# Filler matmuls on the tensor engine at the idle points of the mixing, projection and gather phases

A Trainium2 kernel in raw Bass, reviewed for correctness before it was run.

## The reference

~~~python
import numpy as np
import jax
import jax.numpy as jnp
def _softmax(x, axis=-1):
    return jax.nn.softmax(x, axis=axis)
def _gelu(x):
    return jax.nn.gelu(x, approximate=True)
def _silu(x):
    return jax.nn.silu(x)
def _sigmoid(x):
    return jax.nn.sigmoid(x)
def _layernorm(x, axis=-1, eps=1e-05):
    m = jnp.mean(x, axis=axis, keepdims=True)
    v = jnp.var(x, axis=axis, keepdims=True)
    return (x - m) / jnp.sqrt(v + eps)
def _scatter_add(tgt, idx, src, axis=0):
    return tgt.at[idx].add(src)
def _segment_sum(src, seg, n):
    return jax.ops.segment_sum(src, seg, n)
kernel_name = 'mk_adj_ffn_d2_adj_r2_936846'
def setup_inputs(seed: int=0):
    np.random.seed(seed)
    _w = jnp.asarray
    def _rec_inputs():
        import jax
        import jax.numpy as jnp
        _gk = jax.random.key(seed)
        x = -0.0005207 + 1.001 * jax.random.normal(jax.random.fold_in(_gk, 1), (4096, 128), jnp.float32)
        _w = (1.0 + jnp.arange(4096, dtype=jnp.float32)) ** (-0.5)
        _w = _w / _w.mean()
        _pij = jnp.clip(0.000488281 * _w[:, None] * _w[None, :], 0.0, 1.0)
        _a = jax.random.uniform(jax.random.fold_in(_gk, 2), (4096, 4096)) < _pij
        adj = _a.astype(jnp.int32)
        return (x, adj)
    x, adj = _rec_inputs()
    def _L0_gnn_setup():
        import jax, jax.numpy as jnp
        import numpy as np
        N, D, H = (4096, 128, 128)
        KEEP_RATIO = 0.5
        TEMP = 1.0
        COS_EPS = 0.0001
        NEG = -9000000000000000.0
        def _cos_normalize(x):
            n = jnp.linalg.norm(x, axis=-1, keepdims=True)
            return x / jnp.maximum(n, COS_EPS)
        key = jax.random.key(seed)
        k1, k2, k3, k4 = jax.random.split(key, 4)
        features = jax.random.normal(k1, (N, D), dtype=jnp.float32)
        adj = jax.random.randint(k2, (N, N), 0, 2, dtype=jnp.int32)
        Wq = jax.random.normal(k3, (H, D), dtype=jnp.float32) * 0.001
        Wk = jax.random.normal(k4, (H, D), dtype=jnp.float32) * 0.001
        return {'features': features, 'adj': adj, 'Wq': Wq, 'Wk': Wk}
    _L0_gnn_all = _L0_gnn_setup()
    _L0_gnn_in = {k: v for k, v in _L0_gnn_all.items() if k in ('Wq', 'Wk')}
    del _L0_gnn_all
    def _L0_ffn_setup():
        import math
        import jax, jax.numpy as jnp
        import numpy as np
        CAPACITY_FACTOR = 1.25
        TOP_K = 2
        LN_EPS = 1e-05
        def _layer_norm(x, gamma, beta):
            mu = jnp.mean(x, axis=-1, keepdims=True)
            var = jnp.var(x, axis=-1, keepdims=True)
            return (x - mu) * jax.lax.rsqrt(var + LN_EPS) * gamma + beta
        key = jax.random.key(seed)
        ks = jax.random.split(key, 4)
        B, S, D, F, E = (8, 2048, 128, 256, 8)
        x = jax.random.normal(ks[0], (B, S, D), dtype=jnp.float32)
        Wr = jax.random.normal(ks[1], (D, E), dtype=jnp.float32) / np.sqrt(D)
        br = jnp.zeros((E,), jnp.float32)
        W1 = jax.random.normal(ks[2], (E, D, F), dtype=jnp.float32) / np.sqrt(D)
        b1 = jnp.zeros((E, F), jnp.float32)
        W2 = jax.random.normal(ks[3], (E, F, D), dtype=jnp.float32) / np.sqrt(F)
        b2 = jnp.zeros((E, D), jnp.float32)
        gamma = jnp.ones((D,), jnp.float32)
        beta = jnp.zeros((D,), jnp.float32)
        return {'x': x, 'Wr': Wr, 'br': br, 'W1': W1, 'b1': b1, 'W2': W2, 'b2': b2, 'gamma': gamma, 'beta': beta}
    _L0_ffn_all = _L0_ffn_setup()
    _L0_ffn_in = {k: v for k, v in _L0_ffn_all.items() if k in ('Wr', 'br', 'W1', 'b1', 'W2', 'b2', 'gamma', 'beta')}
    del _L0_ffn_all
    def _L1_gnn_setup():
        import jax, jax.numpy as jnp
        import numpy as np
        N, D_IN, D_OUT = (5000, 128, 128)
        key = jax.random.key(seed)
        k1, k2, k3, k4 = jax.random.split(key, 4)
        def xavier(k, shape, gain=1.414):
            fan_in, fan_out = (shape[0], shape[1])
            bound = gain * np.sqrt(6.0 / (fan_in + fan_out))
            return jax.random.uniform(k, shape, jnp.float32, -bound, bound)
        return {'input': jax.random.normal(k1, (N, D_IN), jnp.float32), 'adj': jax.random.randint(k2, (N, N), 0, 2, jnp.int32), 'M': N, 'W': xavier(k3, (D_IN, D_OUT)), 'b': jnp.zeros((D_OUT,), jnp.float32), 'a': xavier(k4, (D_OUT, 1))}
    _L1_gnn_all = _L1_gnn_setup()
    _L1_gnn_in = {k: v for k, v in _L1_gnn_all.items() if k in ('W', 'b', 'a')}
    del _L1_gnn_all
    def _L1_ffn_setup():
        import jax, jax.numpy as jnp
        import numpy as np
        B, S, D, E, H, K = (4, 2048, 128, 8, 256, 2)
        key = jax.random.key(seed)
        ks = jax.random.split(key, 6)
        x = jax.random.normal(ks[0], (B, S, D), jnp.float32)
        Wg = jax.random.normal(ks[1], (D, E), jnp.float32) * 0.02
        bg = jnp.zeros((E,), jnp.float32)
        W1 = jax.random.normal(ks[2], (E, D, H), jnp.float32) * 0.02
        b1 = jnp.zeros((E, H), jnp.float32)
        W2 = jax.random.normal(ks[3], (E, H, D), jnp.float32) * 0.02
        b2 = jnp.zeros((E, D), jnp.float32)
        return {'x': x, 'Wg': Wg, 'bg': bg, 'W1': W1, 'b1': b1, 'W2': W2, 'b2': b2}
    _L1_ffn_all = _L1_ffn_setup()
    _L1_ffn_in = {k: v for k, v in _L1_ffn_all.items() if k in ('Wg', 'bg', 'W1', 'b1', 'W2', 'b2')}
    del _L1_ffn_all
    return {'x': x, 'adj': adj, 'L0_gnn_Wq': _L0_gnn_in['Wq'], 'L0_gnn_Wk': _L0_gnn_in['Wk'], 'L0_ffn_Wr': _L0_ffn_in['Wr'], 'L0_ffn_br': _L0_ffn_in['br'], 'L0_ffn_W1': _L0_ffn_in['W1'], 'L0_ffn_b1': _L0_ffn_in['b1'], 'L0_ffn_W2': _L0_ffn_in['W2'], 'L0_ffn_b2': _L0_ffn_in['b2'], 'L0_ffn_gamma': _L0_ffn_in['gamma'], 'L0_ffn_beta': _L0_ffn_in['beta'], 'L1_gnn_W': _L1_gnn_in['W'], 'L1_gnn_b': _L1_gnn_in['b'], 'L1_gnn_a': _L1_gnn_in['a'], 'L1_ffn_Wg': _L1_ffn_in['Wg'], 'L1_ffn_bg': _L1_ffn_in['bg'], 'L1_ffn_W1': _L1_ffn_in['W1'], 'L1_ffn_b1': _L1_ffn_in['b1'], 'L1_ffn_W2': _L1_ffn_in['W2'], 'L1_ffn_b2': _L1_ffn_in['b2']}
def reference(x, adj, L0_gnn_Wq, L0_gnn_Wk, L0_ffn_Wr, L0_ffn_br, L0_ffn_W1, L0_ffn_b1, L0_ffn_W2, L0_ffn_b2, L0_ffn_gamma, L0_ffn_beta, L1_gnn_W, L1_gnn_b, L1_gnn_a, L1_ffn_Wg, L1_ffn_bg, L1_ffn_W1, L1_ffn_b1, L1_ffn_W2, L1_ffn_b2):
    import jax
    import jax.numpy as jnp
    def _L0_gnn_ref(features, adj, Wq, Wk):
        import jax, jax.numpy as jnp
        import numpy as np
        N, D, H = (4096, 128, 128)
        KEEP_RATIO = 0.5
        TEMP = 1.0
        COS_EPS = 0.0001
        NEG = -9000000000000000.0
        def _cos_normalize(x):
            n = jnp.linalg.norm(x, axis=-1, keepdims=True)
            return x / jnp.maximum(n, COS_EPS)
        Qn = _cos_normalize(features @ Wq.T)
        Kn = _cos_normalize(features @ Wk.T)
        raw_att = Kn @ Qn.T
        att = jnp.where(adj > 0, raw_att, NEG) * TEMP
        att = jax.nn.softmax(att, axis=1)
        prop_fea = att @ features
        adj_mask = (jnp.sum(adj, axis=1) > 0).astype(features.dtype)[:, None]
        prop_fea = adj_mask * prop_fea + (1.0 - adj_mask) * features
        return (1.0 - KEEP_RATIO) * prop_fea + KEEP_RATIO * features
    def _L0_ffn_ref(x, Wr, br, W1, b1, W2, b2, gamma, beta):
        import math
        import jax, jax.numpy as jnp
        import numpy as np
        CAPACITY_FACTOR = 1.25
        TOP_K = 2
        LN_EPS = 1e-05
        def _layer_norm(x, gamma, beta):
            mu = jnp.mean(x, axis=-1, keepdims=True)
            var = jnp.var(x, axis=-1, keepdims=True)
            return (x - mu) * jax.lax.rsqrt(var + LN_EPS) * gamma + beta
        B, S, D = x.shape
        E = Wr.shape[1]
        N = B * S
        K = TOP_K
        logits = jnp.mean(x, axis=1) @ Wr + br
        routing_weights = jax.nn.softmax(logits, axis=-1)
        capacity = float(math.ceil(N * CAPACITY_FACTOR / E))
        expected_loads = routing_weights.sum(axis=0) * (N / B)
        scale = jnp.where(expected_loads > capacity, capacity / expected_loads, 1.0)
        routing_weights = jax.nn.softmax(routing_weights * scale, axis=-1)
        rw_tok = jnp.broadcast_to(routing_weights[:, None, :], (B, S, E)).reshape(N, E)
        top_w, top_i = jax.lax.top_k(rw_tok, K)
        top_w = jax.nn.softmax(top_w, axis=-1)
        xf = x.reshape(N, D)
        h = jax.nn.gelu(jnp.einsum('nd,edf->enf', xf, W1) + b1[:, None, :], approximate=False)
        y = jnp.einsum('enf,efd->end', h, W2) + b2[:, None, :]
        w_dense = jnp.zeros((N, E), x.dtype).at[jnp.arange(N)[:, None], top_i].add(top_w)
        out = jnp.einsum('ne,end->nd', w_dense, y).reshape(B, S, D)
        out = _layer_norm(out + x, gamma, beta)
        return out
    def _L1_gnn_ref(input, adj, M, W, b, a):
        import jax, jax.numpy as jnp
        import numpy as np
        N, D_IN, D_OUT = (5000, 128, 128)
        h = jnp.tanh(input @ W + b)
        inp = input @ W
        e = (h @ a)[:, 0]
        valid = jnp.sum(h, axis=1) != 0
        mask = (adj[:M] > 0) & valid[None, :]
        neg = jnp.asarray(-1e+30, h.dtype)
        scores = jnp.where(mask, e[None, :], neg)
        m = jnp.max(scores, axis=1, keepdims=True)
        w = jnp.where(mask, jnp.exp(scores - m), 0.0)
        denom = jnp.sum(w, axis=1, keepdims=True)
        att = w / jnp.maximum(denom, 1e-30)
        return att @ inp
    def _L1_ffn_ref(x, Wg, bg, W1, b1, W2, b2):
        import jax, jax.numpy as jnp
        import numpy as np
        B, S, D, E, H, K = (4, 2048, 128, 8, 256, 2)
        Bv, Sv, Dv = x.shape
        gate_scores = x @ Wg + bg
        _, idx = jax.lax.top_k(gate_scores, K)
        mask = jax.nn.one_hot(idx, E, dtype=x.dtype).sum(axis=-2)
        xf = x.reshape(-1, Dv)
        mf = mask.reshape(-1, E)
        h = jax.nn.gelu(jnp.einsum('td,edh->teh', xf, W1) + b1[None], approximate=False)
        y = jnp.einsum('teh,ehd->ted', h, W2) + b2[None]
        out = jnp.einsum('ted,te->td', y, mf)
        return out.reshape(Bv, Sv, Dv)
    x = x + _L0_gnn_ref(_layernorm(x, axis=-1), adj, L0_gnn_Wq, L0_gnn_Wk)
    x = x + _L0_ffn_ref(_layernorm(x, axis=-1)[None], L0_ffn_Wr, L0_ffn_br, L0_ffn_W1, L0_ffn_b1, L0_ffn_W2, L0_ffn_b2, L0_ffn_gamma, L0_ffn_beta)[0]
    x = x + _L1_gnn_ref(_layernorm(x, axis=-1), adj, 4096, L1_gnn_W, L1_gnn_b, L1_gnn_a)
    x = x + _L1_ffn_ref(_layernorm(x, axis=-1)[None], L1_ffn_Wg, L1_ffn_bg, L1_ffn_W1, L1_ffn_b1, L1_ffn_W2, L1_ffn_b2)[0]
    return x
_drawn_inputs = setup_inputs
def setup_inputs(seed=0):
    import zlib
    import numpy as np
    out = dict(_drawn_inputs(seed))
    spreads = {'L0_ffn_br': (0.0, 0.1),
     'L0_ffn_b1': (0.0, 0.427),
     'L0_ffn_b2': (0.0, 0.318),
     'L0_ffn_gamma': (1.0, 0.2),
     'L0_ffn_beta': (0.0, 0.1),
     'L1_gnn_b': (0.0, 0.762),
     'L1_ffn_bg': (0.0, 0.1),
     'L1_ffn_b1': (0.0, 0.8),
     'L1_ffn_b2': (0.0, 0.1)}
    factors = {'L0_gnn_Wq': 5.365,
     'L0_gnn_Wk': 5.389,
     'L0_ffn_Wr': 8.0,
     'L1_ffn_W1': 3.021,
     'L1_ffn_W2': 2.744}
    for name, (base, spread) in spreads.items():
        noise = np.random.default_rng([zlib.crc32(name.encode()), seed]).standard_normal(out[name].shape)
        drawn = base * np.exp(spread * noise) if base else spread * noise
        out[name] = jnp.asarray(drawn.astype(out[name].dtype))
    for name, factor in factors.items():
        out[name] = (out[name] * factor).astype(out[name].dtype)
    return out
~~~

## The kernel before

This version passed the check below.

Parts that the change does not touch are left out, as marked.

~~~python
import math
from contextlib import ExitStack
import numpy as np
import concourse.bass as bass
from concourse import mybir
F32 = mybir.dt.float32
F32R = mybir.dt.float32r
F16 = mybir.dt.float16
BF16 = mybir.dt.bfloat16
I32 = mybir.dt.int32
U32 = mybir.dt.uint32
F8 = mybir.dt.float8e4
ALU = mybir.AluOpType
ACT = mybir.ActivationFunctionType
AX = mybir.AxisListType
P = 128
N = 4096
D = 128
TILES = N // P
SUB = 4
GROUP = SUB * P
GROUPS = N // GROUP
PAIRS = TILES // 2
E = 8
F = 256
FH = F // P
LN_EPS = 1e-5
QK_SCALE = 64.0
V_SCALE = 16.0
ROW = D + 4
ROUTED_STEPS = (2 * (N - GROUP) + E * (2 * P - 1)) // (2 * P)
SLOTS = 2
LAST = GROUPS - 1
def tiles_known_full(chunks):
    return -(-(2 * GROUP * chunks - E * (2 * P - 1)) // (2 * P))
TABLE_CHUNKS = (3, 4, 5, 6, 7)
KNOWN = [0] + [tiles_known_full(c) for c in TABLE_CHUNKS[:-1]] + [ROUTED_STEPS]
FIRST, LOADED = KNOWN[3:5]
REST = ROUTED_STEPS - LOADED
MOST_TILES = N // (2 * P)
LEVEL = 16.0
MOST_LEVELS = 900
SUM_SCALE = 4096.0
PART_SCALE = 2048.0
SKIP = 65536.0
EXPERT_WIDTH = 2 * F + D + FH
# ... lines 47 to 82 left out
def row(ap, t):
    return ap[:, bass.ds(t, 1), :].rearrange("p a d -> p (a d)")
def group_of(ap, g):
    return ap[:, bass.ds(g * SUB, SUB), :].rearrange("p s d -> p (s d)")
def pipelined(eng, count, stages, slots=2):
# ... lines 88 to 100 left out
def prepare(nc, io, sb, ps):
    with ExitStack() as ctx:
        small = lambda name, shape, dt=F32: ctx.enter_context(nc.sbuf_tensor(name, shape, dt))
        sb["spent"] = []
        def sem(name):
            sb["spent"].append(ctx.enter_context(nc.semaphore(name)))
            return sb["spent"][-1]
        RING = 4
# ... lines 109 to 152 left out
        with nc.Block() as block:
# ... lines 154 to 169 left out
            def _(pool):
                nc.gpsimd.memset(sb["ident"][:, :], 0.0).then_inc(ident_ready, 1)
                pool.wait_ge(ident_ready, 1)
                nc.gpsimd.affine_select(out=sb["ident"][:, :], in_=sb["ident"][:, :], compare_op=ALU.not_equal,
# ... lines 174 to 180 left out
                pool.wait_ge(ident_ready, 6)
                nc.gpsimd.tensor_copy(sb["turn"][:, 0:D - 1], sb["ident"][:, 0:D - 1]).then_inc(ident_ready, 1)
                nc.gpsimd.tensor_copy(sb["turn"][:, D:D + 1], sb["ident"][:, D - 1:D]).then_inc(ident_ready, 1)
                nc.gpsimd.tensor_scalar(sb["turn"][:, D - 1:D], sb["ident"][:, D - 1:D], 1.0, None, ALU.subtract)\
                    .then_inc(ident_ready, 1)
# ... lines 186 to 273 left out
            def _(pe):
# ... lines 275 to 292 left out
                pe.wait_ge(centred, 2)
                nc.tensor.matmul(ps[:, 7, 0:E], mean_of[:, :], sb["wr"][:, :], start=True, stop=True).then_inc(router_mean, 1)
                pipelined(pe, GROUPS, [(2, project), (0, turn_features)], slots=RING)
                pe.wait_ge(centred, 3)
# ... lines 297 to 306 left out
def attend(nc, io, sb, ps):
    with ExitStack() as ctx:
        buf = lambda name, shape, dt=F32: ctx.enter_context(nc.sbuf_tensor(name, shape, dt))
        spent_before, sb["spent"] = sb["spent"], []
        def sem(name):
            sb["spent"].append(ctx.enter_context(nc.semaphore(name)))
            return sb["spent"][-1]
        LOADS = 4
        RING = 4
        W = 2 * GROUP
        STEPS = GROUPS * PAIRS
        BLANKS = E * N // (STEPS // 4)
        TAIL_ROWS = 2 * P * ROUTED_STEPS
        TAIL = 5 * P
        TURN_STEP = 1
        ENDING = 29
# ... lines 323 to 332 left out
        SUM_BANK, ROW_BANK = 4, 6
# ... lines 334 to 349 left out
        with nc.Block() as block:
            @block.sync
            def _(sp):
                for k in range(STEPS):
# ... lines 354 to 368 left out
                    if jp == PAIRS - 4:
                        if c:
                            sp.wait_ge(rows_done, c)
                        for r, rows in enumerate((io["x"].rearrange("(g s p) d -> p g s d", p=P, s=SUB), io["feat"])):
                            sp.dma_start(x_feat[:, r, :, :], rows[:, c, :, :]).then_inc(rows_landed, 16)
                sp.wait_ge(blank_out, 16 * (STEPS // 4 + TAIL_ROWS // TAIL))
            @block.gpsimd
# ... lines 376 to 532 left out
def mix_and_project(nc, io, sb, ps):
    with ExitStack() as ctx:
        buf = lambda name, shape, dt=F32: ctx.enter_context(nc.sbuf_tensor(name, shape, dt))
        sem = lambda name: ctx.enter_context(nc.semaphore(name))
        RING = 4
        x1 = tiles_of(sb["x1"][:, :, :])
        xn = sb["xn"]
        e, valid = sb["e"][:, :], sb["valid"][:, :]
        xT_hi, xT_lo = buf("xT1_hi", [P, RING, GROUP], F32R), buf("xT1_lo", [P, RING, GROUP], F32R)
# ... lines 542 to 551 left out
        columns = Carver(w1_all[:, :, :].rearrange("p e f -> p (e f)"))
        xT, tT = columns.take(SLOTS, GROUP), columns.take(SLOTS, GROUP)
        later = Carver(w2_all[:, :, :, :].rearrange("p e f d -> p (e f d)"))
        w, w_last, mean_of, before32 = (later.take(P) for _ in range(4))
# ... lines 556 to 566 left out
        DOWN_BANK, UP_BANK, TURN_BANK, ROUTE_BANK = 0, 2, 6, 2
        GATE_BANK, COLUMN_BANK, SCORE_BANK = 0, 2, 4
        PAIR = 2 * SUB
        BY_ACT = 6
        CONSTS = 9
        Z_ROWS, X_ROWS = (0, 1, 3, 5), (2, 4, 6, 7)
        CHAINS = (1, 2, 2, 1, 1, 1)
        STEPS = 14
        BY_DVE = 3
# ... lines 576 to 622 left out
        with nc.Block() as block:
# ... lines 624 to 640 left out
            def _(pool):
# ... lines 642 to 648 left out
                def scale_outputs(i):
                    for g in (2 * i, 2 * i + 1):
                        pool.wait_ge(z_normal, g + 1)
                        nc.gpsimd.tensor_tensor(tiles(xn, g), tiles(xn, g), spread(gamma), ALU.mult).then_inc(z_scaled, 1)
                for g in range(GROUPS):
                    pool.wait_ge(turned, g + 1)
                    nc.gpsimd.tensor_tensor(tiles(xn, g), tiles(xn, g), spread(bias), ALU.add).then_inc(biased, 1)
                    if g % 2:
                        for h in (g - 1, g):
                            nc.gpsimd.tensor_tensor(tiles(x1, h), tiles(x1, h), spread(beta), ALU.add).then_inc(beta_added, 1)
                    if g == 6:
                        scale_outputs(0)
# ... lines 661 to 684 left out
            def _(dve):
# ... lines 686 to 692 left out
                def normalize(g):
                    for s in range(SUB):
                        t = g * SUB + s
                        ins = nc.vector.scalar_tensor_tensor(out=xn[:, t, :], in0=x1[:, t, :], scalar=rstd[:, t:t + 1],
                                                             in1=shift[:, t:t + 1].to_broadcast([P, D]), op0=ALU.mult, op1=ALU.add)
                    ins.then_inc(xn_dve, 1)
# ... lines 699 to 703 left out
                def send(x):
                    ch.link(nc.vector.tensor_reduce(a[:, :], x, AX.X, ALU.max))
                    nc.vector.tensor_scalar(x, x, a[:, :], None, ALU.subtract).then_inc(route_ready, 1)
                def share_out(x, n, times):
                    e = ex[:, 0:n]
                    dve.wait_ge(exp_ready, times)
                    ch.link(nc.vector.tensor_reduce(b[:, :], e, AX.X, ALU.add))
                    ch.link(nc.vector.reciprocal(b[:, :], b[:, :]))
# ... lines 712 to 748 left out
                def add_outputs(g):
                    dve.wait_ge(down_ready, g + 1)
                    dve.wait_ge(biased, g + 1)
                    nc.vector.tensor_tensor(group_of(xn, g), ps[:, DOWN_BANK + g % SLOTS, :], group_of(xn, g), ALU.add).then_inc(z_ready, 1)
                    dve.wait_ge(z_ready, g + 1)
                    measure(xn, g, Z_ROWS[g // 2]).then_inc(z_measured, 1)
                def add_rows(i):
                    for g in (2 * i, 2 * i + 1):
                        dve.wait_ge(z_scaled, g + 1)
                        dve.wait_ge(beta_added, g + 1)
                        nc.vector.tensor_tensor(group_of(x1, g), group_of(xn, g), group_of(x1, g), ALU.add).then_inc(x2_ready, 1)
                        dve.wait_ge(x2_ready, g + 1)
                        measure(x1, g, X_ROWS[i]).then_inc(x2_measured, 1)
                def scale(n, outputs, sums):
                    dve.wait_ge(z_measured, 2 * outputs)
# ... lines 764 to 795 left out
                for g in range(BY_ACT, GROUPS):
                    for s in range(SUB):
                        t, r = g * SUB + s, X_ROWS[g // 2] * PAIR + g % 2 * SUB + s
                        ins = nc.vector.tensor_scalar(xn[:, t, :], x1[:, t, :], mean2[:, r:r + 1], rstd2[:, r:r + 1], ALU.subtract, ALU.mult)
                    ins.then_inc(xn2_dve, 1)
                for g in range(BY_ACT, GROUPS):
                    dve.wait_ge(turned2, g + 1)
                    dve.wait_ge(projected, g - 1)
                    nc.vector.tensor_copy(xT[:, g % SLOTS, :], ps[:, TURN_BANK + g % 2, :]).then_inc(xT_dve, 1)
                ec = Chain(dve, end_chain)
                dve.wait_ge(node_in, 64)
                ec.mark(nc.vector.tensor_tensor(sb["w_turn"][:, 0:D], w, w_last, ALU.subtract))
                ec.mark(nc.vector.tensor_copy(sb["w_turn"][:, D:D + 1], sb["ident"][:, D - 1:D]))
                ec.mark(nc.vector.memset(sb["lift"][:, :], 0.0))
                ec.mark(nc.vector.memset(sb["todo"][:, :], 1.0))
# ... lines 811 to 837 left out
            def _(act):
                def exponential(times, to, x):
                    act.wait_ge(route_ready, times)
                    nc.scalar.activation(to, x, ACT.Exp).then_inc(exp_ready, 1)
                def normalize_group(g):
                    for s in range(SUB):
                        t = g * SUB + s
                        ins = nc.scalar.activation(xn[:, t, :], x1[:, t, :], ACT.Identity, bias=shift[:, t:t + 1], scale=rstd[:, t:t + 1])
                    ins.then_inc(xn_act, 1)
                def keep_high(g):
# ... lines 848 to 879 left out
                def normalize_again(x, g, chains, pair):
                    act.wait_ge(norm_ready, chains)
                    for s in range(SUB):
                        t, r = g * SUB + s, pair * PAIR + g % 2 * SUB + s
                        ins = nc.scalar.activation(xn[:, t, :], x[:, t, :], ACT.Identity, bias=shift2[:, r:r + 1], scale=rstd2[:, r:r + 1])
                    return ins
                def normalize_outputs(i, chains):
                    for g in (2 * i, 2 * i + 1):
                        normalize_again(xn, g, chains, Z_ROWS[i]).then_inc(z_normal, 1)
                def normalize_sums(i, chains):
                    for g in (2 * i, 2 * i + 1):
                        normalize_again(x1, g, chains, X_ROWS[i]).then_inc(xn2_act, 1)
                def keep_turned(i):
                    for g in (2 * i, 2 * i + 1):
                        act.wait_ge(turned2, g + 1)
                        if g >= SLOTS:
                            act.wait_ge(projected, g - 1)
                        nc.scalar.activation(xT[:, g % SLOTS, :], ps[:, TURN_BANK + g % 2, :], ACT.Copy).then_inc(xT_act, 1)
                def keep_projection(i):
                    for g in (2 * i, 2 * i + 1):
                        act.wait_ge(projected, g + 1)
                        if g >= SLOTS:
                            act.wait_ge(scored, g - 1)
                        nc.scalar.activation(tT[:, g % SLOTS, :], ps[:, COLUMN_BANK + g % 2, :], ACT.Tanh, bias=b_node).then_inc(tanh_ready, 1)
                for g in range(GROUPS):
                    gelus(g)
# ... lines 906 to 929 left out
                act.wait_ge(ones_ready, 1)
                nc.scalar.activation(idle, a_and_one[:, 1:2], ACT.Exp)
            @block.tensor
            def _(pe):
                pe.wait_ge(weights_of_mean, 1)
                nc.tensor.matmul(ps[:, ROUTE_BANK, 0:P], sb["token_sum"][:, :], mean_over, start=True, stop=True).then_inc(summed, 1)
                pe.wait_ge(mean_ready, 1)
                nc.tensor.matmul(ps[:, ROUTE_BANK + 1, 0:E], mean_column, sb["wr"][:, :], start=True, stop=True).then_inc(logits_ready, 1)
                def turn(g):
                    if g == BY_DVE:
                        pe.wait_ge(xn_dve, 1)
                    else:
                        pe.wait_ge(xn_act, g + 1 - (g > BY_DVE))
                    if g >= 2:
                        pe.wait_ge(xT_lo_ready, g - 1)
                    for s in range(SUB):
                        ins = nc.tensor.transpose(ps[:, TURN_BANK + g % 2, s * P:(s + 1) * P], xn[:, g * SUB + s, :], sb["ident"][:, :])
                    ins.then_inc(turned, 1)
                def up(g):
                    pe.wait_ge(xT_lo_ready, g + 1)
                    for n in range(4):
                        if g:
                            pe.wait_ge(gelu_ready, 4 * (g - 1) + n + 1)
                        part = lambda w: w[:, n // 2, (n % 2) * P:(n % 2 + 1) * P]
                        out = ps[:, UP_BANK + n, :]
                        u = g % RING
                        nc.tensor.matmul(out, part(w1_lo), xT_hi[:, u, :], start=True, stop=False)
                        nc.tensor.matmul(out, part(w1_hi), xT_lo[:, u, :], start=False, stop=False)
                        nc.tensor.matmul(out, part(w1_hi), xT_hi[:, u, :], start=False, stop=True).then_inc(up_ready, 1)
                def down(g):
                    u = g % SLOTS
                    pe.wait_ge(gelu_ready, 4 * g + 4)
                    if g >= SLOTS:
                        pe.wait_ge(z_ready, g - SLOTS + 1)
                    for s in range(SUB):
                        for n in range(4):
                            ins = nc.tensor.matmul(ps[:, DOWN_BANK + u, s * P:(s + 1) * P], hT[:, u, n, s * P:(s + 1) * P],
                                                   w2[:, n // 2, n % 2, :], start=(n == 0), stop=(n == 3))
                    ins.then_inc(down_ready, 1)
                turn(0)
                turn(1)
                pe.wait_ge(w1_lo_ready, 1)
                for g in range(GROUPS):
                    up(g)
                    if g + 2 < GROUPS:
                        turn(g + 2)
                    if g:
                        if g == 1:
                            pe.wait_ge(w2_ready, 1)
                        down(g - 1)
                down(GROUPS - 1)
                pe.wait_ge(gate_in, 32)
                pe.wait_ge(consts_ready, CONSTS)
                pe.wait_ge(z_ready, GROUPS - 1)
                nc.tensor.matmul(ps[:, GATE_BANK, 0:E], mean_of, wg[:, :], start=True, stop=True).then_inc(gate_mean, 1)
                pe.wait_ge(node_in, 64)
                pe.wait_ge(ones_ready, 1)
                def turn_again(i):
                    for g in (2 * i, 2 * i + 1):
                        if g < BY_ACT:
                            pe.wait_ge(xn2_act, g + 1)
                        else:
                            pe.wait_ge(xn2_dve, g - BY_ACT + 1)
                        if g >= 2:
                            rows_kept(pe, g - 2)
                        for s in range(SUB):
                            ins = nc.tensor.transpose(ps[:, TURN_BANK + g % 2, s * P:(s + 1) * P], xn[:, g * SUB + s, :], sb["ident"][:, :])
                        ins.then_inc(turned2, 1)
                def project(i):
                    for g in (2 * i, 2 * i + 1):
                        rows_kept(pe, g)
                        if g >= 2:
                            pe.wait_ge(tanh_ready, g - 1)
                        nc.tensor.matmul(ps[:, COLUMN_BANK + g % 2, :], w, xT[:, g % SLOTS, :], start=True, stop=True).then_inc(projected, 1)
                def score(i):
                    for g in (2 * i, 2 * i + 1):
                        pe.wait_ge(tanh_ready, g + 1)
                        for s in range(SUB):
                            at_ = g // 2 * 2 * SUB + 2 * s
                            ins = nc.tensor.matmul(ps[:, SCORE_BANK + g % 2, at_:at_ + 2], tT[:, g % SLOTS, s * P:(s + 1) * P], a_and_one,
                                                   start=True, stop=True)
                        ins.then_inc(scored, 1)
                for i in range(GROUPS // 2):
                    turn_again(i)
                    if i:
                        score(i - 1)
                    project(i)
                score(GROUPS // 2 - 1)
def gather_and_route(nc, io, sb, ps):
    with ExitStack() as ctx:
        buf = lambda name, shape, dt=F32: ctx.enter_context(nc.sbuf_tensor(name, shape, dt))
        sem = lambda name: ctx.enter_context(nc.semaphore(name))
        each_level = []
        def level_sem(name):
            each_level.append(sem(name))
            return each_level[-1]
        LEAST = SUM_SCALE * float(np.exp(-LEVEL - 1.0))
        VALUE_SLOTS = 2
        parts = buf("parts", [P, TILES, 2, D], F16)
        values = buf("values", [P, VALUE_SLOTS, SUB, D])
        sumsT = buf("sumsT3", [P, GROUP])
        exponent, weight = buf("exponent", [P, TILES]), buf("weight", [P, TILES])
        spare = buf("spare", [P, 1])
        take, inverse = (buf(n, [P, SUB])[:, :] for n in ("take", "inverse"))
        e, valid, xn, left = sb["e"], sb["valid"], sb["xn"], sb["left"]
        mask = sb["mask"][:, :].bitcast(F8)
        x_tiles = tiles_of(sb["x1"][:, :, :])
        rows = buf("rows", [P, 2, SLOTS, SUB, ROW])
        wg, bg, ids, place, before, ones, step, full = (sb[n] for n in ("wg", "bg", "ids", "place", "before", "ones", "step", "full"))
        todo, lift = sb["todo"], sb["lift"]
        xT = buf("xT3", [P, GROUP])
        mean, var, rstd, shift, t0, t1 = (buf(n, [P, TILES]) for n in ("mean3", "var3", "rstd3", "shift3", "t30", "t31"))
        gates, top = buf("gates", [P, SUB, E]), buf("gates_top", [P, SUB, 8])
        index_i, index = buf("gates_index_i", [P, SUB, 8], U32), buf("gates_index", [P, SUB, 8])
        choice = buf("choice", [P, 2, SUB, E])
        chosen = buf("chosen", [P, SLOTS, SUB, E], BF16)
        earlier = buf("earlier", [P, SLOTS, SUB + 1, E], BF16)
        region = buf("region", [P, E])
        at = buf("at", [P, SUB, E])
        product = buf("product", [P, 2, SUB, E])
        slots, slots_f = buf("slots", [P, 2, TILES], I32), buf("slots_f", [P, 2, SUB])
        count, ends, many, coef = (buf(n, [P, E]) for n in ("count", "ends_of", "many", "coef"))
        ordered = buf("ordered", [P, E, E])
        passed = buf("passed", [P, REST, E])
        filled = passed[:, 0:MOST_TILES, :].rearrange("p t e -> p (t e)").rearrange("p (e t) -> p e t", t=MOST_TILES)
        expert_of, first = buf("expert_of", [P, REST]), buf("first", [P, REST])
        bound, used, used_first = sb["bound"], sb["used"], buf("used_first", [P, 1])
        weights, table = buf("weights", [P, E, EXPERT_WIDTH]), buf("table", [1, 2, ROUTED_STEPS], I32)
        ROW_BANK, TURN_BANK, SMALL_BANK = 4, 4, 5
        SMALL_AT = GROUP // 4 + SUB
# ... lines 1060 to 1101 left out
        RING = 4
        LOADS = 8
        OUTS = (3, 6)
        WEIGHTS = 3
# ... lines 1106 to 1113 left out
        CHOOSE_AT, STAGE_AT, DENSE_AT = FIRST, FIRST, FIRST + 3
        DENSE_UP = {FIRST + 5 + 2 * e: e for e in range(E // 2 + 1)}
        DENSE_DOWN = {FIRST + 7 + 2 * e: e for e in range(E // 2)}
        UPS_LEFT, DOWNS_LEFT = range(len(DENSE_UP), E), range(len(DENSE_DOWN), E)
# ... lines 1118 to 1138 left out
        def tokens_out(k):
            if rest(k):
                return ps[:, k % 2, 0:2 * P]
            return ps[:, 2 * ((STEP_HOOKS[k][0] - 1) % 2), 0:2 * P]
        up_out = ps[:, 6, :]
        down_out = ps[:, 7, 0:2 * D]
        SUMS_AT, TURN_AT, GATE_AT, RANK_HOOK = 1, 4, 5, 10
        STEP_AT = (2, 7, 11, 14)
        STEP_HOOKS = [(LAST - 3, STEP_AT[3])] + [(c, h) for c in range(LAST - 2, GROUPS) for h in STEP_AT] + [(GROUPS, 0), (GROUPS, 1)]
# ... lines 1148 to 1155 left out
        PER_CHUNK = 16 * 2 * SUB
# ... lines 1157 to 1160 left out
        with nc.Block() as block:
# ... lines 1162 to 1215 left out
            def _(pe):
# ... lines 1217 to 1233 left out
                def turn_sums(c):
# ... lines 1235 to 1237 left out
                    for s in range(SUB):
                        ins = nc.tensor.matmul(rows_back[:, s, 0:D + 1], sumsT[:, s * P:(s + 1) * P], sb["w_turn"][:, :], start=True, stop=True)
                    ins.then_inc(rows_turned, 1)
                def turn(c):
                    for s in range(SUB):
                        ins = nc.tensor.transpose(ps[:, TURN_BANK, s * P:(s + 1) * P], x_tiles[:, c * SUB + s, :], sb["ident"][:, :])
                    return ins
                def gate():
                    for s in range(SUB):
                        ins = nc.tensor.matmul(gate_out[:, s, :], xT[:, s * P:(s + 1) * P], wg[:, :], start=True, stop=True)
                    return ins
                def rank(c):
                    u = c % SLOTS
                    nc.tensor.matmul(rank_out.rearrange("p s e -> p (s e)"), before[:, :], chosen[:, u, :, :].rearrange("p s e -> p (s e)"),
                                     start=True, stop=False)
                    return nc.tensor.matmul(rank_out.rearrange("p s e -> p (s e)"), ones[:, :],
                                            earlier[:, u, 0:SUB, :].rearrange("p s e -> p (s e)"), start=False, stop=True)
                def rank_and_total(c):
                    rank(c)
                    return nc.tensor.matmul(count_out, ones[:, :], earlier[:, c % SLOTS, SUB, :], start=True, stop=True)
                def turn_rows(k):
                    if k < FIRST:
# ... lines 1260 to 1265 left out
                    for h in range(2):
                        ins = nc.tensor.transpose(tokens_out(k)[:, h * P:(h + 1) * P], sorted_rows[:, k, h, 0:D], sb["ident"][:, :])
                    ins.then_inc(tile_turned[rest(k)], 1)
                def up(k):
# ... lines 1270 to 1273 left out
                    for f in range(FH):
                        ins = nc.tensor.matmul(up_out[:, part_of(f)], current[:, k % WEIGHTS, f * P:(f + 1) * P],
                                               tokens[:, k % RING, :], start=True, stop=True)
                    ins.then_inc(up_ready[rest(k)], 1)
                def down(k):
                    pe.wait_ge(gelu_ready[rest(k)], FH * (nth(k) + 1))
                    if tile_before(k, 1) is not None:
                        pe.wait_ge(y_ready[rest(k)], nth(k))
                    for h in range(2):
                        for f in range(FH):
                            ins = nc.tensor.matmul(down_out[:, h * D:(h + 1) * D], hT[:, k % SLOTS, f, h * P:(h + 1) * P],
                                                   current[:, k % WEIGHTS, F + f * D:F + (f + 1) * D], start=(f == 0), stop=(f == FH - 1))
                    ins.then_inc(down_ready[rest(k)], 1)
                def dense_up(e_):
                    pe.wait_ge(dense_x_ready, 1)
                    if e_:
                        pe.wait_ge(dense_gelu_ready, FH * e_)
                    for f in range(FH):
                        ins = nc.tensor.matmul(ps[:, 2 + f, :], weights[:, e_, f * P:(f + 1) * P], dense_x[:, :], start=True, stop=True)
                    ins.then_inc(dense_up_ready, 1)
                def dense_down(e_):
                    pe.wait_ge(dense_gelu_ready, FH * (e_ + 1))
                    pe.wait_ge(last_chosen, 1)
                    if e_ >= 2:
                        pe.wait_ge(dense_read, e_ - 1)
                    for n in range(SUB):
                        for f in range(FH):
                            ins = nc.tensor.matmul(ps[:, 4 + e_ % 2, n * P:(n + 1) * P], dense_h[:, e_ % SLOTS, f, n * P:(n + 1) * P],
                                                   weights[:, e_, F + f * D:F + (f + 1) * D], start=(f == 0), stop=(f == FH - 1))
                    ins.then_inc(dense_down_ready, 1)
                def step_of(i):
                    if 0 <= i - 1 < FIRST:
                        up(i - 1)
                    if 0 <= i - 2 < FIRST:
                        down(i - 2)
                    if i < FIRST:
                        turn_rows(i)
                def level_of(level):
                    pe.wait_ge(level_open, level)
                    pe.sem_inc(entered, 1)
                    for c in range(GROUPS):
                        def between(h, c=c):
                            if c and h == SUMS_AT:
                                if c > 1:
                                    pe.wait_ge(xT_ready, c - 1)
                                    pe.wait_ge(ranks_read, c - 1)
                                turn_sums(c - 1)
                            if c and h == TURN_AT:
                                pe.wait_ge(rows_added, c)
                                turn(c - 1).then_inc(turned, 1)
                            if c and h == GATE_AT:
                                pe.wait_ge(xT_ready, c)
                                gate().then_inc(gates_ready, 1)
                            if c and h == RANK_HOOK:
                                pe.wait_ge(chosen_ready, c)
                                (rank_and_total if c in TABLE_CHUNKS else rank)(c - 1).then_inc(ranked, 1)
                            for i in steps_at(c, h):
                                step_of(i)
                        gather_chunk(c, between)
                    for i in steps_at(GROUPS, 0):
                        step_of(i)
                    pe.wait_ge(xT_ready, LAST)
                    pe.wait_ge(ranks_read, LAST)
                    turn_sums(LAST)
                    for i in steps_at(GROUPS, 1):
                        step_of(i)
                    for k in range(FIRST, LOADED):
                        pe.wait_ge(rows_in[0][k % LOADS], 16 * (k // LOADS + 1))
                    pe.wait_ge(tokens_ready[0], FIRST)
                    pe.wait_ge(y_ready[0], FIRST)
                    pe.sem_inc(level_done["pe"], 1)
                levels(pe, level_of)
                turn_rows(FIRST)
                turn_rows(FIRST + 1)
                pe.wait_ge(last_added, 1)
                turn(LAST).then_inc(last_turned, 1)
                up(FIRST)
                pe.wait_ge(last_xT, 1)
                gate().then_inc(last_gates, 1)
                for k in range(FIRST, ROUTED_STEPS):
# ... lines 1354 to 1358 left out
                    if k == DENSE_AT:
                        pe.wait_ge(last_staged, 1)
                        for n in range(SUB):
                            ins = nc.tensor.transpose(ps[:, TURN_BANK, n * P:(n + 1) * P], rows[:, 0, LAST % SLOTS, n, 0:D], sb["ident"][:, :])
                        ins.then_inc(dense_turned, 1)
                    if k in DENSE_UP:
# ... lines 1365 to 1372 left out
            def _(act):
# ... lines 1374 to 1382 left out
                def stage(c, again):
                    for s in range(SUB):
                        t = c * SUB + s
                        ins = nc.scalar.activation(rows[:, again, c % SLOTS, s, 0:D], x_tiles[:, t, :], ACT.Identity, bias=shift[:, t:t + 1], scale=rstd[:, t:t + 1])
                    return ins
                def keep_turned():
                    return nc.scalar.activation(xT[:, :], ps[:, TURN_BANK, :], ACT.Copy)
                def gelus(k):
                    act.wait_ge(up_ready[rest(k)], nth(k) + 1)
                    if nth(k) >= SLOTS:
                        act.wait_ge(down_ready[rest(k)], nth(k) - SLOTS + 1)
                    for f in range(FH):
                        nc.scalar.activation(hT[:, k % SLOTS, f, :], up_out[:, part_of(f)], ACT.Gelu,
                                             bias=current[:, k % WEIGHTS, 2 * F + D + f:2 * F + D + f + 1]).then_inc(gelu_ready[rest(k)], 1)
                def load_weights(k):
# ... lines 1398 to 1421 left out
                def level_of(level):
                    nc.scalar.activation(spare[:, :], sb["ident"][:, 0:1], ACT.Exp)
                    act.wait_ge(level_open, level)
                    act.sem_inc(entered, 1)
# ... lines 1426 to 1474 left out
            def _(pool):
                nc.gpsimd.memset(xn[:, :, D - 1:D], 1.0).then_inc(ones_column, 1)
                for n in range(2):
                    nc.gpsimd.memset(rows[:, n, :, :, D + 1:ROW], 0.0).then_inc(rows_blank, 1)
                pool.wait_ge(rows_blank, 2)
                def number(c):
                    return nc.gpsimd.tensor_copy(rows[:, :, c % SLOTS, :, D:D + 1].bitcast(I32), ids[:, c, :, :].unsqueeze(3))
                def scatter(c, landed):
                    for s in range(SUB):
                        t = c * SUB + s
                        for n in range(2):
                            nc.gpsimd.indirect_dma_start(
                                out=io["sorted"][:, :], out_offset=bass.IndirectOffsetOnAxis(ap=slots[:, n, t:t + 1].bitcast(U32), axis=0),
                                in_=rows[:, n, c % SLOTS, s, :], in_offset=None, bounds_check=E * N - 1, oob_is_err=False)\
                                .then_inc(landed, 16)
                def dispatch(level, c):
# ... lines 1491 to 1527 left out
            def _(dve):
                fixed = Chain(dve, fixed_chain)
                def make_values(g):
                    tiles = slice(g * SUB, (g + 1) * SUB)
                    nc.vector.tensor_tensor(values[:, g % VALUE_SLOTS, :, :], xn[:, tiles, :], weight[:, tiles].unsqueeze(2).to_broadcast([P, SUB, D]),
                                            ALU.mult).then_inc(values_ready, 1)
                def keep_low(g):
# ... lines 1535 to 1730 left out
                for g in range(LAST):
                    if left_ and g:
                        dense_add(left_.pop(0))
                    dve.wait_ge(both_in[g], 16)
                    rows_of = group_of(x_tiles, g)
                    part = lambda c: both[:, g, c, :, :].rearrange("p s d -> p (s d)")
                    nc.vector.tensor_tensor(part(0), part(0), part(1), ALU.add).then_inc(pair_added, 1)
                    dve.wait_ge(pair_added, g + 1)
                    nc.vector.tensor_tensor(rows_of, rows_of, part(0), ALU.add).then_inc(mixed_added, 1)
def build(nc, io):
    with ExitStack() as ctx:
        sb = {}
        sb["x1"] = ctx.enter_context(nc.sbuf_tensor("x1", [P, GROUPS, GROUP], F32))
        sb["stats"] = ctx.enter_context(nc.sbuf_tensor("stats", [P, TILES, 6], F32))
        sb["ident"] = ctx.enter_context(nc.sbuf_tensor("ident", [P, P], F32))
        for name, shape in (("mean1", [P, TILES]), ("var1", [P, TILES]), ("rstd1", [P, TILES]), ("shift1", [P, TILES]), ("token_sum", [P, D]),
                            ("wr", [P, E]), ("br", [P, E])):
            sb[name] = ctx.enter_context(nc.sbuf_tensor(name, shape, F32))
        ps = ctx.enter_context(nc.psum_tensor("ps", [P, 8, 512], F32))
        with ExitStack() as graph:
            sb["mask"] = graph.enter_context(nc.sbuf_tensor("mask", [P, TILES * N], mybir.dt.uint8))
            with ExitStack() as attention:
                sb["v32"] = attention.enter_context(nc.sbuf_tensor("v32", [P, PAIRS, D], F32))
                sb["v16"] = attention.enter_context(nc.sbuf_tensor("v16", [P, PAIRS, 2, D], F16))
                sb["turn"] = attention.enter_context(nc.sbuf_tensor("turn", [P, D + 1], F32))
                sb["qT"] = attention.enter_context(nc.sbuf_tensor("qT", [P, 2, N], F16))
                prepare(nc, io, sb, ps)
                attend(nc, io, sb, ps)
            with ExitStack() as rows:
                for name, shape, dt in (("e", [P, TILES], F32), ("valid", [P, TILES], F32), ("left", [P, 1], F32),
# ... lines 1761 to 1764 left out
                    sb[name] = rows.enter_context(nc.sbuf_tensor(name, shape, dt))
                mix_and_project(nc, io, sb, ps)
                gather_and_route(nc, io, sb, ps)
def kernel(x, adj, L0_gnn_Wq, L0_gnn_Wk, L0_ffn_Wr, L0_ffn_br, L0_ffn_W1, L0_ffn_b1, L0_ffn_W2, L0_ffn_b2,
# ... lines 1769 to 1787 left out
    for name, a in laid.items():
        a = np.ascontiguousarray(a)
        arrays[f"in_{name}"] = a
        io[name] = nc.dram_tensor(f"in_{name}", a.shape, mybir.dt.from_np(a.dtype), kind="ExternalInput").ap()
    io["feat"] = nc.dram_tensor("feat_spill", [P, GROUPS, SUB, D], F32).ap()
    io["sorted"] = nc.dram_tensor("sorted_rows_spill", [E * N + ROUTED_STEPS * 2 * P, ROW], F32).ap()
    io["mixed"] = nc.dram_tensor("mixed_spill", [2 * N, D], F32).ap()
    io["out"] = nc.dram_tensor("out", [N, D], F32, kind="ExternalOutput").ap()
# ... lines 1796 to 1798 left out
~~~

## The change

The tensor engine's clock falls back when the array sits idle, so the change fills three known waits with matmuls whose results nobody uses. A helper `keep_awake` multiplies the identity by data already in SBUF and writes into a PSUM bank that is free at that moment. It runs around the first two transposes of `mix_and_project` and after its last `score`; three matmuls of the same form run at the start of each level in `gather_and_route`. No semaphore is added or changed, so the real matmuls that follow should find a warm array and give the same results.

~~~diff
--- before.py
+++ after.py
@@ -965,10 +965,15 @@
                         for n in range(4):
                             ins = nc.tensor.matmul(ps[:, DOWN_BANK + u, s * P:(s + 1) * P], hT[:, u, n, s * P:(s + 1) * P],
                                                    w2[:, n // 2, n % 2, :], start=(n == 0), stop=(n == 3))
                     ins.then_inc(down_ready, 1)
+                def keep_awake(bank, rows, times):
+                    for _ in range(times):
+                        nc.tensor.matmul(ps[:, bank, :], sb["ident"][:, :], rows, start=True, stop=True)
                 turn(0)
+                keep_awake(DOWN_BANK, group_of(xn, 0), 1)
                 turn(1)
+                keep_awake(DOWN_BANK, group_of(xn, 0), 3)
                 pe.wait_ge(w1_lo_ready, 1)
                 for g in range(GROUPS):
                     up(g)
                     if g + 2 < GROUPS:
@@ -1014,8 +1019,9 @@
                     if i:
                         score(i - 1)
                     project(i)
                 score(GROUPS // 2 - 1)
+                keep_awake(COLUMN_BANK, xT[:, 0, :], 3)
 def gather_and_route(nc, io, sb, ps):
     with ExitStack() as ctx:
         buf = lambda name, shape, dt=F32: ctx.enter_context(nc.sbuf_tensor(name, shape, dt))
         sem = lambda name: ctx.enter_context(nc.semaphore(name))
@@ -1310,8 +1316,10 @@
                         turn_rows(i)
                 def level_of(level):
                     pe.wait_ge(level_open, level)
                     pe.sem_inc(entered, 1)
+                    for _ in range(3):
+                        nc.tensor.matmul(up_out, sb["ident"][:, :], sb["x1"][:, 0, :], start=True, stop=True)
                     for c in range(GROUPS):
                         def between(h, c=c):
                             if c and h == SUMS_AT:
                                 if c > 1:
~~~

## The check

The check is the build for the chip, then a run in the instruction-level simulator with its race detector on. The run must end, and the outputs must be finite and agree with the reference within bounds. The ways it can end:

A. it passes
B. a data race: two accesses to the same memory (SBUF, PSUM or DRAM) that nothing orders, a PSUM bank conflict among them
C. a semaphore race: a wait that different increments can meet, or an increment or clear that is not ordered with a wait and can change what the wait sees
D. deadlock or hang: instructions wait on each other for ever, whether the build finds the cycle, the simulator stops, or the run times out
E. NaN or inf turns up in an output or on the way
F. wrong values: finite, but they differ from the reference by more than the check allows
G. a read of memory that was never written or still holds another tile's data, or an access out of bounds
H. the build refuses the kernel: no space, an operand or instruction that the hardware rules do not allow, or a check of the builder such as low-precision accumulation
I. the chip stops the program with an error

## The review, before the run

The new instructions increment nothing and wait on nothing, so every count of increments against waits is unchanged. What remains is what each filler matmul reads and writes, and who else touches that memory.

**1. Start of `mix_and_project`: `keep_awake(DOWN_BANK, group_of(xn, 0), 1)` and then 3 more.**

- **Read after write.** ACT writes group 0 of `xn`, since `BY_DVE` is 3. `turn(0)` waits for `xn_act` to reach 1 before the fillers run, so this direction is ordered.
- **Write after read.** The next writer of the same bytes is Pool. For g = 0 it runs `pool.wait_ge(turned, g + 1)` and then `nc.gpsimd.tensor_tensor(tiles(xn, g), tiles(xn, g), spread(bias), ALU.add)`, in place over group 0.
- **What `turned` covers.** `turned` becomes 1 at the last transpose of `turn(0)`, through `ins.then_inc(turned, 1)`. Before the change that transpose was PE's last read of group 0 before Pool's add, so the wait was enough.
- **Position of the fillers.** All four now come after that increment in PE's stream and read all 512 columns of group 0. By the visible loop's wait alone, Pool may write as soon as `turned` is 1.
- **First filler.** The next PE increment behind it is `turned` = 2 from `turn(1)`. Pool's visible loop asks for that only for g = 1, after it has already issued the g = 0 write.
- **Other three fillers.** They follow `turn(1)`. The first PE increment behind them is `up_ready` in `up(0)`, which Pool's visible code does not wait for before the g = 0 add.
- **Timing.** `turn(1)` may also hold PE until `xn_act` reaches 2.
- **Consequence.** The PE read and the Pool write of `xn` group 0 are unordered. The product is discarded, so outputs would be unchanged, but a race detector judges the accesses and not the use of the result.
- **Hidden lines.** Pool's setup lines before its loop are not shown. They would close this for all four fillers only by waiting on PE progress as late as `up(0)`, which is unlikely.

The PSUM side is safe. Bank 0 is next written by `down(0)` on the same in-order engine with `start=(n == 0)`. `add_outputs` reads it only after `down_ready`. Earlier uses of the bank belong to the previous block.

**2. After the last `score`: `keep_awake(COLUMN_BANK, xT[:, 0, :], 3)`.**

- Bank 2 is last read by ACT's Tanh for g = 6. `score(3)` waits for `tanh_ready` at 7 and then 8, so that read has finished.
- `xT` slot 0 last held g = 6, copied by DVE. `project` ran `rows_kept(pe, g)` before using it, and no later group overwrites it in this block.
- The score readers use banks 4 and 5, so there is no bank conflict. Safe.

**3. Start of a level: three matmuls into `up_out`, reading `sb["x1"][:, 0, :]`.**

- `up_out` is bank 6. Its earlier reader is ACT's `gelus`. The previous level ends with PE waiting on `y_ready[0]` at `FIRST`, which follows `down`, which follows the gelus. On the first level the block boundary separates it from `TURN_BANK`.
- DVE updates the rows of `x1` group 0 only after `rows_turned`. PE raises that in `turn_sums(0)`, behind the fillers in program order. Safe.

**Shapes and dtypes.** The stationary operand is the 128 by 128 identity and the moving operand is 128 by 512. The output is one full 2 KiB bank, within the one-bank limit in the Trainium skill's "PSUM — Partial Sum Buffer". `xn` and `x1` are already transposed against `ident`. `xT` is already the moving operand of a 512-column matmul.

**Numerics and initialisation.** No filler output is read. Every operand has been written, and each real accumulation into those banks begins with its own `start`. No NaN and no wrong values are expected.

**Deadlock.** No wait was added, so none is possible from this change.

Least trusted: the fillers after `turn(0)` and `turn(1)` reading `xn` group 0 against Pool's in-place bias add.

Chances: A 6%, B 89%, C 1%, D 0.5%, E 0.5%, F 1%, G 0.5%, H 1%, I 0.5%.
Forecast: B.

## The result

The version failed with a data race.

~~~text
RaceCondition: Single-core race (core 0)
WRITE(xn) without proper synchronization with prior op READ(xn) which is PE instruction #1455, but this WRITE is only synchronized with PE instructions through #1452.
Prior Instruction I-6059 :  PE Matmult out=[dt.float32@ps_set:[[4096, 128], [1, 512]]] in=[dt.float32@xn_set:[[4096, 128], [1, 512]], dt.float32@ident_set:[[128, 128], [1, 128]]] start_tensor_calc=True stop_tensor_calc=True tile_size=(128, 128) tile_position=(0, 0) 
Current Instruction I-5204 :  PL TensorTensor wait:S[turned]>=1 out=[dt.float32@xn_set:[[4096, 128], [1, 512]]] in=[dt.float32@xn_set:[[4096, 128], [1, 512]], dt.float32@bias_set:[[128, 128], [0, 4], [1, 128]]] op=AluOpType.add  update:S[biased]++1
~~~

## The repair

A later version passed the same check. Against the failing version:

~~~diff
--- before.py
+++ after.py
@@ -960,25 +960,25 @@
                     u = g % SLOTS
                     pe.wait_ge(gelu_ready, 4 * g + 4)
                     if g >= SLOTS:
                         pe.wait_ge(z_ready, g - SLOTS + 1)
                     for s in range(SUB):
                         for n in range(4):
                             ins = nc.tensor.matmul(ps[:, DOWN_BANK + u, s * P:(s + 1) * P], hT[:, u, n, s * P:(s + 1) * P],
                                                    w2[:, n // 2, n % 2, :], start=(n == 0), stop=(n == 3))
                     ins.then_inc(down_ready, 1)
-                def keep_awake(bank, rows, times):
+                def keep_awake(bank, times):
                     for _ in range(times):
-                        nc.tensor.matmul(ps[:, bank, :], sb["ident"][:, :], rows, start=True, stop=True)
+                        nc.tensor.matmul(ps[:, bank, 0:P], sb["ident"][:, :], sb["ident"][:, :], start=True, stop=True)
                 turn(0)
-                keep_awake(DOWN_BANK, group_of(xn, 0), 1)
+                keep_awake(DOWN_BANK, 3)
                 turn(1)
-                keep_awake(DOWN_BANK, group_of(xn, 0), 3)
+                keep_awake(DOWN_BANK, 10)
                 pe.wait_ge(w1_lo_ready, 1)
                 for g in range(GROUPS):
                     up(g)
                     if g + 2 < GROUPS:
                         turn(g + 2)
                     if g:
                         if g == 1:
                             pe.wait_ge(w2_ready, 1)
                         down(g - 1)
@@ -1014,19 +1014,19 @@
                             ins = nc.tensor.matmul(ps[:, SCORE_BANK + g % 2, at_:at_ + 2], tT[:, g % SLOTS, s * P:(s + 1) * P], a_and_one,
                                                    start=True, stop=True)
                         ins.then_inc(scored, 1)
                 for i in range(GROUPS // 2):
                     turn_again(i)
                     if i:
                         score(i - 1)
                     project(i)
                 score(GROUPS // 2 - 1)
-                keep_awake(COLUMN_BANK, xT[:, 0, :], 3)
+                keep_awake(COLUMN_BANK, 12)
 def gather_and_route(nc, io, sb, ps):
     with ExitStack() as ctx:
         buf = lambda name, shape, dt=F32: ctx.enter_context(nc.sbuf_tensor(name, shape, dt))
         sem = lambda name: ctx.enter_context(nc.semaphore(name))
         each_level = []
         def level_sem(name):
             each_level.append(sem(name))
             return each_level[-1]
         LEAST = SUM_SCALE * float(np.exp(-LEVEL - 1.0))
@@ -1311,20 +1311,20 @@
                     if 0 <= i - 1 < FIRST:
                         up(i - 1)
                     if 0 <= i - 2 < FIRST:
                         down(i - 2)
                     if i < FIRST:
                         turn_rows(i)
                 def level_of(level):
                     pe.wait_ge(level_open, level)
                     pe.sem_inc(entered, 1)
-                    for _ in range(3):
-                        nc.tensor.matmul(up_out, sb["ident"][:, :], sb["x1"][:, 0, :], start=True, stop=True)
+                    for _ in range(10):
+                        nc.tensor.matmul(up_out[:, 0:P], sb["ident"][:, :], sb["ident"][:, :], start=True, stop=True)
                     for c in range(GROUPS):
                         def between(h, c=c):
                             if c and h == SUMS_AT:
                                 if c > 1:
                                     pe.wait_ge(xT_ready, c - 1)
                                     pe.wait_ge(ranks_read, c - 1)
                                 turn_sums(c - 1)
                             if c and h == TURN_AT:
                                 pe.wait_ge(rows_added, c)
~~~

## Which parts matter

Each of these was run through the same check:

- only the part of the repair at lines 1320 to 1321 (from `for _ in range(3):`) of the failing version: failed with a data race, as before
- the repair without its part at lines 1320 to 1321 (from `for _ in range(3):`) of the failing version: passed the check

## Why

**Cause.** The fault lies in an added call in `mix_and_project`: `keep_awake(DOWN_BANK, group_of(xn, 0), 3)` after `turn(1)`. Each filler matmul streams all 512 columns of group 0 of `xn` into the tensor engine.

Pool overwrites the same bytes in place. Its loop runs `pool.wait_ge(turned, g + 1)` and then `nc.gpsimd.tensor_tensor(tiles(xn, g), tiles(xn, g), spread(bias), ALU.add).then_inc(biased, 1)`. For g = 0 the wait is `turned` >= 1.

**Order of events.**

1. The four transposes of `turn(0)` read group 0, and the last raises `turned` to 1 through `ins.then_inc(turned, 1)`.
2. In code order the first filler comes next. Then come `turn(1)`, the other three fillers, and `up(0)`.
3. Pool's own wait for its g = 0 add is met once `turned` is 1. That proves PE's work only up to the last transpose of `turn(0)`.
4. The next increment behind the first filler is `turned` = 2, which Pool's unprinted wait on `bias_ready` before its loop already implies. The next behind the other three is `up_ready` in `up(0)`, which the printed Pool code never waits for before the g = 0 add.

Before the change, the last transpose of `turn(0)` was the last PE read of those bytes until Pool had written them. The same wait was therefore enough.

**The message.** The current instruction is the Pool add with `wait:S[turned]>=1` and `update:S[biased]++1`. Since the wait is g + 1, this is g = 0. The prior instruction is a `Matmult` with 512 columns of `xn` moving and `ident` as the other operand, which is the shape of the fillers. The write is synchronized with PE "through #1452", while the read is #1455.

**What the repair removes.** In `mix_and_project` the fillers now use `sb["ident"][:, :]` for both operands. No filler there touches `xn`, so the conflicting read no longer exists. This cures the race: Pool's wait again covers every PE read of group 0 before the add. No write to `ident` appears in the printed code of this block; the printed writes are in `prepare`.

**What has nothing to do with it.** The change to the three matmuls in `level_of`, from `sb["x1"][:, 0, :]` to `ident`, is not part of the cure. Applied alone it failed as before, and the repair without it passed. The new repeat counts (3, 10, 12, 10) go with the narrower 128-column matmuls and order nothing.

The call after the last `score` also changed, from `xT[:, 0, :]` to `ident`. It was not run on its own. It never read `xn`, and by the code its old form looks ordered, so its change most likely follows from the helper's new signature.

**Not settled.** The tool names one instruction, and how it numbers PE instructions is not shown, so #1452 and #1455 alone do not settle which of the four fillers it is. If each PE instruction takes one number and #1452 is the last transpose of `turn(1)`, the gap of three points to the third filler behind it. By the code the three fillers after `turn(1)` are unordered with the Pool add. Moving the increment of `turned` in `turn(1)` behind the three fillers would also order them; not run.

## On a chip

By the code the outputs would come out right, because the fillers' product in bank 0 is never read and `down(0)` overwrites it with `start=(n == 0)`, while Pool's add does not depend on what PE reads. The access is still truly unordered: the Trainium skill's "Trainium Architecture — The Big Picture" says the engines run independently and calls unsynchronized access to the same memory a real hazard. Nothing was run on a chip.

## The review in hindsight

The review was right in letter and cause. The deciding step was to ask what `turned` proves once PE instructions follow its increment: "All four now come after that increment in PE's stream and read all 512 columns of group 0." It then looked for the next PE increment behind each filler and compared it with the value Pool waits for at g = 0. The tool reported exactly that pair.

It also judged the other two sites safe. The run of the repair without the `level_of` part bears this out for the `x1` fillers; the old `xT` fillers were not run apart.

One real weakness is in how the `x1` site was closed. "DVE updates the rows of `x1` group 0 only after `rows_turned`" was stated without a quoted wait, and the lines printed show no such wait on DVE. The conclusion held, but the run settled it and the review did not.

## What to carry to other kernels

When an instruction is added after one that carries an increment, list every wait on that semaphore. A wait that this increment satisfies proves the engine's work only up to the increment, so that wait does not cover a new read behind it against a later overwrite of the same bytes.
A discarded result does not exempt an instruction: the race detector judges the accesses. Let filler work read a buffer that nobody writes in that phase, such as the identity here, and check its PSUM write against that bank's other users like any other write.
